# A change to a kernel

A Trainium2 kernel in raw Bass. Each change is traced through the code before it is run; then its result is given, and at the end why.

## The inputs

From the reference program:

~~~python
kernel_name = 'mk_xattn_ffn_d1_seqx_r8_71bc03'
~~~

The reference program's inputs, by name, type and shape:

~~~text
x: float32 [16, 128, 128]
ctx_1024: float32 [16, 128, 128]
L0_xattn_Wq: float32 [8, 64]
L0_xattn_bq: float32 [64]
L0_xattn_Wk: float32 [8, 64]
L0_xattn_bk: float32 [64]
L0_xattn_Wv: float32 [8, 64]
L0_xattn_bv: float32 [64]
L0_xattn_Wo: float32 [1024, 128]
L0_xattn_bo: float32 [128]
L0_ffn_router_w: float32 [128, 8]
L0_ffn_wv: float32 [8, 128, 512]
L0_ffn_sv: float32 [8, 1, 512]
L0_ffn_w: float32 [8, 128, 512]
L0_ffn_s: float32 [8, 1, 512]
L0_ffn_w1: float32 [8, 512, 128]
L0_ffn_s1: float32 [8, 1, 128]
~~~

## The kernel

This version passes the check below. Parts that the changes do not touch are left out, as marked.

~~~python
import math
from contextlib import ExitStack
import concourse.bass as bass
from concourse import mybir
ALU = mybir.AluOpType
ACT = mybir.ActivationFunctionType
AX_X = mybir.AxisListType.X
F32 = mybir.dt.float32
I32 = mybir.dt.int32
U32 = mybir.dt.uint32
P = 128
NT = 16
G = 4
NG = NT // G
H = 16
HD = 8
# ... lines 17 to 37 left out
SENT = TILES - KEPT
# ... lines 39 to 44 left out
XB = 18
EPS = 1e-5
SCALE = DK ** -0.5
def xattn_moe_kernel(nc, x, ctx, Wq, bq, Wk, bk, Wv, bv, Wo, bo, router_w, wv, sv, w, s, w1, s1, out):
    stack = ExitStack()
    with stack:
        def sb(name, shape, dt=F32):
            return stack.enter_context(nc.sbuf_tensor(name, shape, dt))
        def sem(name):
            return stack.enter_context(nc.semaphore(name))
        bank = [stack.enter_context(nc.psum_tensor(f"bank{i}", [P, 512], F32)) for i in range(8)]
        halves = {"at": 256}
        def in_bank7(*shape):
            many = 1
            for n in shape:
                many *= n
            at = slice(halves["at"], halves["at"] + many)
            halves["at"] += many
            assert halves["at"] <= 512
            if len(shape) == 1:
                return bank[7][:, at]
            return bank[7][:, at].rearrange("p (a b) -> p a b", a=shape[0])
        expert_col, best = in_bank7(G, E), in_bank7(G)
        r_sum, r_inv, place = in_bank7(G), in_bank7(G), in_bank7(TOP, G)
        routed = nc.dram_tensor("routed", [ROWS, ROWW], F32, kind="Internal").ap()
        expert_out = nc.dram_tensor("expert_out", [TOP * TOKENS, P], F32, kind="Internal").ap()
        ident = sb("ident", [P, P])
        ones = sb("ones", [P, P])
        before = sb("before", [P, P])
        head_mask = sb("head_mask", [P, H])
        minus_half = sb("minus_half", [P, NT])
        eps = sb("eps", [P, NT])
        pause_dve, pause_act = sb("pause_dve", [P, 2]), sb("pause_act", [P, 1])
        expert_no = sb("expert_no", [P, G, E])
        keep = sb("keep", [P, E, G + 1])
        tile_edges = sb("tile_edges", [P, E, NT])
        tile_no = sb("tile_no", [P, TILES, E])
        pad_rows = sb("pad_rows", [P, G, ROWW])
        q9 = sb("q9", [HD + 1, DK])
        k9 = sb("k9", [HD + 1, DK])
        v9 = sb("v9", [HD + 1, 2 * DK])
        qT = sb("qT", [DK, HD + 1])
        kT = sb("kT", [DK, HD + 1])
        vT = sb("vT", [P, HD + 1])
        qT_rep = sb("qT_rep", [DK, H, HD])
        bq_rep = sb("bq_rep", [DK, P])
        wv2 = sb("wv2", [P, 2 * HD + 1])
        wo_sb = sb("wo_sb", [P, HD, P])
        out_bias = sb("out_bias", [HD + 1, P])
        bias_col = sb("bias_col", [P, 1])
        o_projT = sb("o_projT", [P, P])
        out_biasT = sb("out_biasT", [P, HD])
        q_proj = sb("q_proj", [P, HD + 1, H])
        wq_sum = sb("wq_sum", [DK, 1])
        o_proj = sb("o_proj", [P, P])
        router = sb("router", [P, E])
        x_sb = sb("x_sb", [P, NT, P])
        ctx_sb = sb("ctx_sb", [P, NT, P])
        ctx_ig = sb("ctx_ig", [P, NT, HD, H])
        stats = sb("stats", [P, NT, 6])
        mv = sb("mv", [P, NT, 2])
        rstd = sb("rstd", [P, NT])
        shift = sb("shift", [P, NT])
        vtmp = sb("vtmp", [P, NT])
# ... lines 109 to 114 stand in the diff
        probs = sb("probs", [P, 2, H, H])
        rowsum = sb("rowsum", [P, 2, H])
        rowinv = sb("rowinv", [P, 2, H])
        pv = sb("pv", [P, 2, H, H, HD])
        zT = sb("zT", [P, 2, P])
        mv2 = sb("mv2", [P, NT, 2])
        vtmp2 = sb("vtmp2", [P, G])
        centre2 = sb("centre2", [P, G])
        root_p = sb("root_p", [P, G])
        sum2 = sb("sum2", [P, NT])
        squares = sb("squares", [P, 2, P])
        rstd2 = sb("rstd2", [P, G])
        shift2 = sb("shift2", [P, G])
        rows_of = [sb(f"rows{b}", [P, G, TOP, ROWW]) for b in range(3)]
        dest = sb("dest", [P, NT, TOP])
        gates_of = [sb(f"gates{b}", [P, G, TOP]) for b in range(3)]
        xn2 = sb("xn2", [P, G, P])
        xn2T = sb("xn2T", [P, G, P])
        top8 = sb("top8", [P, G, E])
        order = sb("order", [P, G, E], U32)
        r2 = sb("r2", [P, G, E + TOP])
        r3 = sb("r3", [P, G, E + TOP])
        pick = sb("pick", [P, TOP, G, E])
        picked_of = [sb(f"picked{b}", [P, E, G + 1]) for b in range(2)]
        runs = sb("runs", [P, E, G + 1])
        slot_of = sb("slot_of", [P, TOP, G, E])
        pos_of = [sb(f"pos{b}", [P, TOP, G], I32) for b in range(3)]
        over = sb("over", [P, E, NT])
        n_tiles = sb("n_tiles", [P, E])
        tile_end = sb("tile_end", [P, E])
        jump = sb("jump", [P, E])
        passed = sb("passed", [P, TILES, E])
        jumps = sb("jumps", [P, TILES, E])
        tile_e = sb("tile_e", [P, TILES])
        tile_row = sb("tile_row", [P, TILES])
        w_off = sb("w_off", [P, TILES], I32)
        s_off = sb("s_off", [P, TILES], I32)
        row_off = sb("row_off", [P, TILES], I32)
        early_end = sb("early_end", [P, 1 + E])
        early = sb("early", [P, (LEVELS + 1) * E + 1])
        ends = sb("ends", [P, LEVELS, E])
        jump_left = sb("jump_left", [P, E])
        next_region = sb("next_region", [P, LEVELS, E])
        in_turned = {"at": 0}
        def after_attention(*shape):
            many = math.prod(shape)
            at = slice(in_turned["at"], in_turned["at"] + many)
            in_turned["at"] += many
            assert in_turned["at"] <= NT * P
            flat_ctx = ctx_ig[:, :, :, :].rearrange("p t i h -> p (t i h)")
            axes = "abc"[:len(shape)]
            return flat_ctx[:, at].rearrange(f"p ({' '.join(axes)}) -> p {' '.join(axes)}", **dict(zip(axes, shape)))
        passed2 = after_attention(LEFT, LEVELS * E)
        jumps2 = after_attention(LEFT, LEVELS * E)
        over2 = after_attention(LEVELS, E, NT)
        n_tiles2 = sb("n_tiles2", [P, LEVELS, E])
        tile_end2 = sb("tile_end2", [P, LEVELS * E])
        jump2 = sb("jump2", [P, LEVELS, E])
        laps = sb("laps", [P, LEFT])
        left_no = sb("left_no", [P, LEFT])
        g_sb = sb("g_sb", [P, E * F])
        v_sb = sb("v_sb", [P, E * F])
        g_scale = sb("g_scale", [P, E * F])
        w1_sb = sb("w1_sb", [P, E * F])
        xs = sb("xs", [P, XB, ROWW])
        xsT = sb("xsT", [P, 2, P])
        g_tile = sb("g_tile", [P, 2, F])
        v_tile = sb("v_tile", [P, 2, F])
        yo = sb("yo", [P, XB, P])
        token_rows = sb("token_rows", [P, LAST * P + 1])
        kept_dest = sb("kept_dest", [P, KEPT])
        not_before = after_attention(LAST * P + 1)
        whose = ctx_sb[:, 0:KEPT * LAST, :].rearrange("p (n m) d -> p n (m d)", n=KEPT)
        sv_rows = sb("sv_rows", [E * FC, P])
        sv_col = sb("sv_col", [P, E * FC])
        s1_sb = wo_sb[:, :, :].rearrange("p c n -> p (c n)")
        act_sb = sb("act_sb", [P, 2, F])
        hid = sb("hid", [P, 2, F])
        xs_i = xs[:, :, :].bitcast(I32)
        got = [pv[:, g // 2, (g % 2) * HD:(g % 2 + 1) * HD, :, :].rearrange("p g h i -> p (g h i)")
               for g in range(NG)]
        fin = qk[:, :, :, :].rearrange("p a (q i) s -> p (a q) (i s)", q=2)
        ld_small, ld_wo, ld_bo, ld_router, ld_sv = (sem(n) for n in (
            "ld_small", "ld_wo", "ld_bo", "ld_router", "ld_sv"))
        ld_x = [sem(f"ld_x{g}") for g in range(NG)]
        ld_ctx = [sem(f"ld_ctx{g}") for g in range(NG)]
        ld_wv, ld_wg, ld_gs, ld_w1, ld_s1 = (sem(n) for n in ("ld_wv", "ld_wg", "ld_gs", "ld_w1", "ld_s1"))
        pool_set = sem("pool_set")
        setup_pe, setup_dve, setup_step = sem("setup_pe"), sem("setup_dve"), sem("setup_step")
        ln1_mv, ln1_rstd, ln1_shift = sem("ln1_mv"), sem("ln1_rstd"), sem("ln1_shift")
        ln1_eps, ln1_centre = sem("ln1_eps"), sem("ln1_centre")
# ... lines 206 to 212 stand in the diff
        pv_pool, pv_dve = sem("pv_pool"), sem("pv_dve")
        zT_psum, zT_ready, o_psum, x2_ready = (sem(n) for n in ("zT_psum", "zT_ready", "o_psum", "x2_ready"))
        sv_ready, bias_psum = sem("sv_ready"), sem("bias_psum")
        w1_scaled = sem("w1_scaled")
        mean2_ready = sem("mean2_ready")
        mv2_ready, eps2_ready, rstd2_ready, centre2_ready, shift2_ready = (
            sem(n) for n in ("mv2_ready", "eps2_ready", "rstd2_ready", "centre2_ready", "shift2_ready"))
        xn2_ready, carry_ready, meta_ready = sem("xn2_ready"), sem("carry_ready"), sem("meta_ready")
        rows_ready, xn2T_psum, xn2T_ready, logits_psum = (
            sem(n) for n in ("rows_ready", "xn2T_psum", "xn2T_ready", "logits_psum"))
        logits_shifted, logits_exp, picked_ready, gates_ready, rank_psum, pos_ready = (
            sem(n) for n in ("logits_shifted", "logits_exp", "picked_ready", "gates_ready", "rank_psum", "pos_ready"))
        route_step = sem("route_step")
        scattered = [[sem(f"scattered{g}_{b}") for b in range(2)] for g in range(NG)]
        counts_psum, counts_read, table_step, early_ready, mid_ready, table_ready, spared = (
            sem(n) for n in ("counts_psum", "counts_read", "table_step", "early_ready", "mid_ready", "table_ready", "spared"))
        pool_table, left_ready = sem("pool_table"), sem("left_ready")
        prefilled = [sem(f"prefilled{g}") for g in range(NG)]
        xs_loaded = [sem(f"xs_loaded{b}") for b in range(XB)]
        y_sent = [sem(f"y_sent{b}") for b in range(XB)]
        xsT_psum, xsT_ready, gate_psum, val_psum = (
            sem(n) for n in ("xsT_psum", "xsT_ready", "gate_psum", "val_psum"))
        g_tile_ready, v_tile_ready = sem("g_tile_ready"), sem("v_tile_ready")
        act_ready, hid_ready, y_psum, yo_ready = (sem(n) for n in ("act_ready", "hid_ready", "y_psum", "yo_ready"))
        CHUNKS = [(0, 4), (4, 4), (8, 4), (12, 2), (14, 2)]
        AFTER = (0, 0, 0, 1, 2)
        assert all(t0 + many <= DONE[a] for (t0, many), a in zip(CHUNKS, AFTER)) and CHUNKS[-1][0] == DONE[-2]
        got_rows = [sem(f"got_rows{n}") for n in range(len(CHUNKS))]
        pair_sum, fin_ready, stored = sem("pair_sum"), sem("fin_ready"), sem("stored")
        cleared, tokens_set, token_step, whose_ready, kept_psum = (
            sem(n) for n in ("cleared", "tokens_set", "token_step", "whose_ready", "kept_psum"))
        POOL_SET, EPS_SET = 17, 8
        SHARES = {3: 4, 6: 8, 7: 6, 10: 8, 11: 6}
        assert sum(SHARES.values()) == E * FC
        AHEAD = 2
        POOL_KEYS = 11
        NORM, LOGITS, PLACES = 6, 7, 8
        EARLY_TABLE = EARLY_G * G + 3
        POOL_TILES = NT - 2
        def sends(n):
            return {9: 2, 10: 3, 11: 5, 12: G * TOP} if n < EARLY_G - 1 else {9: 2, 11: G * TOP}
        def tile_at(g, j, lag):
            t = g * G + (AHEAD + j - lag)
            if isinstance(t, int) and not 0 <= t < NT:
                return None
            return t, (AHEAD + j - lag) % 2
        def quarter_of(j, lag):
            return (AHEAD + j - lag) % G
        def q_bank(b):
            return bank[1 + 4 * b]
        def group_at(g, j, lag):
            if (AHEAD + j - lag) % G:
                return None
            n = g + (AHEAD + j - lag) // G
            return None if isinstance(n, int) and not 0 <= n < NG else (n,)
        def picked_at(n):
            return picked_of[n % 2][:, :, 1:].rearrange("p e t -> p t e")
        def carry_at(n):
            return picked_of[n % 2][:, :, 0]
# ... lines 272 to 275 left out
        def first_on(t):
            return not isinstance(t, int) or t >= 1
# ... lines 278 to 280 left out
        def values(eng, t, b, g0, g1):
            many = g1 - g0
            keys = ctx_sb[:, t, :].rearrange("p (g i) -> p g i", g=H)
            return eng.tensor_tensor(pv[:, b, g0:g1, :, :],
                                     probs[:, b, :, g0:g1].rearrange("p h g -> p g h").unsqueeze(3).to_broadcast([P, many, H, HD]),
                                     keys[:, g0:g1, :].unsqueeze(2).to_broadcast([P, many, H, HD]), ALU.mult)
# ... lines 287 to 315 left out
        def experts_of(eng, table, at, many):
            table(eng.tensor_tensor_scan(tile_end[:, :], ones[:, 0:E], n_tiles[:, :], 0.0, ALU.mult, ALU.add))
            table(eng.tensor_tensor(passed[:, 0:many, :], tile_no[:, 0:many, :],
                                    tile_end[:, :].unsqueeze(1).to_broadcast([P, many, E]), ALU.is_ge))
# ... lines 320 to 322 left out
        def jumps_of(eng, table, at, many):
            table(eng.tensor_tensor(jumps[:, 0:many, :], passed[:, 0:many, :],
                                    jump[:, :].unsqueeze(1).to_broadcast([P, many, E]), ALU.mult))
            table(eng.tensor_reduce(tile_row[:, at], jumps[:, 0:many, :], AX_X, ALU.add))
        def pair_of(n):
            t0, many = CHUNKS[n]
            first = t0 % G * P
            part = fin[:, t0 // G, first:first + many * P].rearrange("p (t d) -> p t d", t=many)
            return got_of(t0, many).rearrange("p t (k d) -> p t k d", k=TOP), part, x_sb[:, t0:t0 + many, :]
        twice = lambda w: w.unsqueeze(1).to_broadcast([w.shape[0], 2, DK])
        SMALL = ((q9[0:HD, :], Wq), (k9[0:HD, :], Wk), (q9[HD:HD + 1, :], bq.unsqueeze(0)),
                 (v9[0:HD, :].rearrange("p (a v) -> p a v", a=2), twice(Wv)), (k9[HD:HD + 1, :], bk.unsqueeze(0)),
                 (v9[HD:HD + 1, :].rearrange("p (a v) -> p a v", a=2), twice(bv.unsqueeze(0))))
        out_rows = out.rearrange("t p d -> p t d")
        with nc.Block() as block:
            @block.sync
            def _(sp):
# ... lines 340 to 364 left out
                for n in range(NG):
                    rows = blocks[:, n * G * P:(n + 1) * G * P, :].rearrange("e (p r) w -> p e (r w)", p=P)
                    sp.dma_start(rows, pad_rows[:, :, :].rearrange("p r w -> p (r w)").unsqueeze(1).to_broadcast([P, E, G * ROWW])).then_inc(
# ... lines 368 to 407 left out
            def _(pool):
# ... lines 409 to 414 left out
                built(pool.memset(ident[:, :], 0.0))
                built(pool.affine_select(out=ident[:, :], in_=ident[:, :], compare_op=ALU.not_equal, fill=1.0,
                                         base=0, pattern=[[-1, P]], channel_multiplier=1))
                built(pool.memset(head_mask[:, :], SCALE))
                built(pool.affine_select(out=head_mask[:, :], in_=head_mask[:, :], compare_op=ALU.is_ge, fill=0.0,
                                         base=0, pattern=[[-HD, H]], channel_multiplier=1))
                built(pool.affine_select(out=head_mask[:, :], in_=head_mask[:, :], compare_op=ALU.is_ge, fill=0.0,
                                         base=HD - 1, pattern=[[HD, H]], channel_multiplier=-1))
# ... lines 423 to 471 left out
                def step(g, j):
                    if a := group_at(g, j, NORM):
                        second_rstd(a[0])
                    a = tile_at(g, j, 1)
# ... lines 476 to 527 left out
                second_rstd(NG - 1, 0, G - 1, NG)
                scatters(NG - 2, 2, 4)
                second_rstd(NG - 1, G - 1, G, NG + 1)
                scatters(NG - 2, 4, 6)
                left_table(True)
                scatters(NG - 2, 6, G * TOP)
                scatters(NG - 1, 0, G * TOP)
                def owners(n):
                    c = (SENT + n) % XB
                    pool.wait_ge(xs_loaded[c], 16 * ((SENT + n) // XB + 1))
                    pool.tensor_copy(kept_dest[:, n:n + 1], xs_i[:, c, P:P + 1]).then_inc(token_step, 1)
                    pool.wait_ge(token_step, 2 * n + 1)
                    if n:
                        pool.wait_ge(whose_ready, n)
                    pool.tensor_scalar(not_before[:, :], token_rows[:, :], kept_dest[:, n:n + 1], 0.0,
                                       ALU.subtract, ALU.is_le).then_inc(token_step, 1)
                    pool.wait_ge(token_step, 2 * n + 2)
                    pool.tensor_tensor(whose[:, n, :], not_before[:, 0:LAST * P], not_before[:, 1:],
                                       ALU.subtract).then_inc(whose_ready, 1)
                pool.wait_ge(cleared, 16)
                pool.wait_ge(tokens_set, 1)
                for t in range(SENT):
                    pool.wait_ge(yo_ready, t + 1)
                    if t >= 2:
                        pool.wait_ge(y_sent[(t - 2) % XB], 16 * ((t - 2) // XB + 1))
                    pool.indirect_dma_start(
                        out=expert_out[:, :],
                        out_offset=bass.IndirectOffsetOnAxis(ap=xs_i[:, t % XB, P:P + 1], axis=0),
                        in_=yo[:, t % XB, :], in_offset=None,
                        bounds_check=last_dest, oob_is_err=False).then_inc(y_sent[t % XB], 16)
                    if 0 <= t - OWNERS < KEPT:
                        owners(t - OWNERS)
            @block.scalar
            def _(act):
                act.sem_inc(xn2T_ready, 1)
                act.sem_inc(rows_ready, TOP)
                for to, frm in SMALL[0::2]:
                    act.dma_start(to, frm).then_inc(ld_small, 16)
                act.wait_ge(pool_set, EPS_SET)
                nc.scalar.activation(pause_act[:, :], eps[:, 0:1], ACT.Identity)
                act.dma_start(wo_sb[:, :, :], Wo.rearrange("(c p) n -> p c n", p=P)).then_inc(ld_wo, 16)
                act.dma_start(out_bias[HD:HD + 1, :], bo.unsqueeze(0)).then_inc(ld_bo, 16)
                act.dma_start(sv_rows[:, :], sv.rearrange("e a (c p) -> (e a c) p", p=P)).then_inc(ld_sv, 16)
                act.dma_start(router[:, :], router_w).then_inc(ld_router, 16)
                def turn(g):
                    at = slice(g * G, g * G + G)
                    act.wait_ge(ld_ctx[g], 16)
                    nc.scalar.copy(ctx_ig[:, at, :, :],
                                   ctx_sb[:, at, :].rearrange("p t (h i) -> p t i h", h=H)).then_inc(ctx_turned, 1)
                def load_gelu():
                    nc.scalar.activation(pause_act[:, :], eps[:, 0:1], ACT.Gelu_apprx_tanh)
                def step(g, j):
                    if a := tile_at(g, j, 1):
                        exponentials(a[0])
                    if a := tile_at(g, j, 3):
                        residual(a[0])
                        second_mean(a[0])
                        second_squares(a[0])
                    if a := group_at(g, j, LOGITS):
                        normed(a[0], G // 2)
                    if a := tile_at(g, j, 0):
                        t, b = a
                        act.wait_ge(sT_psum, t + 1)
                        if first_on(t):
                            act.wait_ge(s_psum, t)
                        nc.scalar.copy(scoresT[:, :, :].rearrange("p c t -> p (c t)"),
                                       bank[2][:, 0:2 * P]).then_inc(sT_ready, 1)
                    for n, turns in enumerate(((-1, 0), (-1, 3), (0, 0), (0, 1))):
                        if (g, j) == turns:
                            turn(n)
                    if a := group_at(g, j, LOGITS):
                        turned(a[0])
                    if a := group_at(g, j, PLACES):
                        logits_exponentials(a[0])
                        rows_but_gates(a[0])
                    if a := tile_at(g, j, -2):
# ... lines 604 to 611 stand in the diff
                        normed(a[0], 0, G // 2)
                    if a := tile_at(g, j, 2):
                        z_turned(a[0])
                    if a := tile_at(g, j, -3):
                        first_normed(a[0])
                    if a := group_at(g, j, PLACES):
                        gates_in(a[0])
                def value_scales(now):
                    if now == min(SHARES):
                        act.wait_ge(ld_w1, 16)
                        act.wait_ge(sv_ready, 1)
                    first = sum(SHARES[n] for n in SHARES if n < now)
                    for c in range(first, first + SHARES[now]):
                        chunk = w1_sb[:, c * P:c * P + P]
                        nc.scalar.activation(chunk, chunk, ACT.Copy, scale=sv_col[:, c:c + 1]).then_inc(w1_scaled, 1)
                def first_normed(t):
                    if t % G == 0:
                        act.wait_ge(ln1_shift, t // G + 1)
                    if second_on(t):
                        act.wait_ge(xnT_psum, t - 1)
                    nc.scalar.activation(xn[:, t % 2, :], x_sb[:, t, :], ACT.Identity, scale=rstd[:, t:t + 1],
                                         bias=shift[:, t:t + 1]).then_inc(xn_ready, 1)
                def z_turned(t):
                    if t == 0:
                        act.wait_ge(bias_psum, 1)
                        nc.scalar.copy(bias_col[:, :], bank[6][:, 64:65])
                    act.wait_ge(zT_psum, t + 1)
                    if second_on(t):
                        act.wait_ge(o_psum, t - 1)
                    nc.scalar.copy(zT[:, t % 2, :], bank[4][:, 0:P]).then_inc(zT_ready, 1)
                def residual(t):
                    act.wait_ge(o_psum, t + 1)
                    nc.scalar.activation(x_sb[:, t, :], bank[4][:, P:2 * P], ACT.Copy,
                                         accum_out=sum2[:, t:t + 1]).then_inc(x2_ready, 1)
                def second_mean(t):
                    act.wait_ge(x2_ready, t + 1)
                    nc.scalar.activation(mv2[:, t, 0:1], sum2[:, t:t + 1], ACT.Copy,
                                         scale=-float(P) ** -1.5).then_inc(mean2_ready, 1)
                def second_squares(t):
                    act.wait_ge(mean2_ready, t + 1)
                    nc.scalar.activation(squares[:, t % 2, :], x_sb[:, t, :], ACT.Square, scale=float(P) ** -0.5,
                                         bias=mv2[:, t, 0:1], accum_out=mv2[:, t, 1:2]).then_inc(mv2_ready, 1)
                def gates_in(n):
                    rows, gates = rows_of[set_of(n)], gates_of[set_of(n)]
                    act.wait_ge(gates_ready, n + 1)
                    nc.scalar.copy(rows[:, :, :, P + 1], gates[:, :, :]).then_inc(meta_ready, 1)
                def exponentials(t):
                    act.wait_ge(s_shifted, t + 1)
                    if second_on(t):
                        act.wait_ge(pv_pool, t - 1)
                        act.wait_ge(pv_dve, t - 1)
                    nc.scalar.activation(probs[:, t % 2, :, :], shifted[:, t % 2, :, :], ACT.Exp).then_inc(p_ready, 1)
                def normed(n, first=0, end=G, done=None):
                    act.wait_ge(shift2_ready, n + 1 if done is None else done)
                    act.wait_ge(rows_ready, (n + 1) * TOP)
                    act.wait_ge(xn2T_psum, n + 1)
                    for m in range(first, end):
                        t = n * G + m
                        nc.scalar.activation(xn2[:, m, :], x_sb[:, t, :], ACT.Identity, scale=rstd2[:, m:m + 1],
                                             bias=shift2[:, m:m + 1]).then_inc(xn2_ready, 1)
                def turned(n):
                    act.wait_ge(xn2T_psum, n + 2)
                    act.wait_ge(logits_psum, n + 1)
                    nc.scalar.copy(xn2T[:, :, :].rearrange("p t n -> p (t n)"), bank[6][:, :]).then_inc(xn2T_ready, 1)
                def rows_but_gates(n):
# ... lines 677 to 681 left out
                    for k in range(TOP):
                        nc.scalar.copy(rows[:, :, k, 0:P], xn2[:, :, :]).then_inc(rows_ready, 1)
                    nc.scalar.copy(rows_i[:, :, :, P], dest[:, bass.ds(n * G, G), :]).then_inc(meta_ready, 1)
# ... lines 685 to 687 left out
                def value_weights(t, c):
# ... lines 689 to 698 left out
                    nc.scalar.copy(v_tile[:, c % 2, :], v_sb[:, bass.ds(at, F)]).then_inc(v_tile_ready, 1)
                def rows_turned(t, c):
                    act.wait_ge(xsT_psum, t + 1)
                    nc.scalar.copy(xsT[:, c % 2, :], bank[0][:, 0:P]).then_inc(xsT_ready, 1)
# ... lines 703 to 744 left out
                gelu(2, 2)
                normed(NG - 1, G - 1, G, NG + 1)
                rows_turned(4, 4)
                turned(NG - 1)
                value_weights(4, 4)
                gelu(3, 3)
                logits_exponentials(NG - 1)
                load_gelu()
                rows_turned(5, 5)
                value_weights(5, 5)
                gelu(4, 4)
                rows_but_gates(NG - 1)
                rows_turned(6, 6)
                value_weights(6, 6)
                gelu(5, 5)
                gates_in(NG - 1)
                ffn_steps(act, ffn, 4)
                for n, (t0, many) in enumerate(CHUNKS[:-1]):
                    act.wait_ge(fin_ready, n + 1)
                    act.dma_start(out_rows[:, t0:t0 + many, :], x_sb[:, t0:t0 + many, :]).then_inc(stored, 16)
            @block.tensor
            def _(pe):
                pe.sem_inc(logits_psum, 1)
                pe.sem_inc(xn2T_psum, 1)
                def keep_warm(many, at=bank[7]):
                    for _ in range(many):
                        nc.tensor.matmul(at[:, 0:P], ident[:, :], ident[:, :], start=True, stop=True)
                pe.wait_ge(pool_set, 2)
                keep_warm(9)
                pe.wait_ge(ld_small, 16 * len(SMALL))
                nc.tensor.transpose(bank[0][0:DK, 0:HD + 1], q9[:, :], ident[0:HD + 1, 0:HD + 1])
                nc.tensor.transpose(bank[0][0:DK, 16:17 + HD], k9[:, :], ident[0:HD + 1, 0:HD + 1])
                nc.tensor.transpose(bank[0][:, 32:33 + HD], v9[:, :], ident[0:HD + 1, 0:HD + 1]).then_inc(setup_pe, 1)
                keep_warm(6)
                pe.wait_ge(setup_dve, 1)
                nc.tensor.matmul(bank[1][:, 0:HD + 1], qT_rep[:, :, :].rearrange("p h i -> p (h i)"), kT[:, :],
                                 start=True, stop=True)
                nc.tensor.matmul(bank[1][:, 16:17 + HD], bq_rep[:, :], kT[:, :], start=True, stop=True).then_inc(setup_pe, 1)
                keep_warm(4)
                pe.wait_ge(setup_dve, 2)
                def value_product():
                    pe.wait_ge(ld_sv, 16)
                    nc.tensor.transpose(bank[6][:, 0:E * FC], sv_rows[:, :], ident[0:E * FC, 0:E * FC])
                    pe.wait_ge(ld_wo, 16)
                    many = 2 * HD + 1
                    for c in range(HD):
                        mm = nc.tensor.matmul(bank[4][:, c * many:(c + 1) * many], wo_sb[:, c, :], wv2[:, :],
                                              start=True, stop=True)
                    mm.then_inc(setup_pe, 1)
                def value_turned():
                    pe.wait_ge(setup_dve, 4)
                    nc.tensor.transpose(bank[7][:, 0:P], o_projT[:, :], ident[:, :])
                    nc.tensor.transpose(bank[7][0:HD, P:2 * P], out_biasT[:, :], ident[:, :]).then_inc(setup_pe, 1)
                def step(g, j):
                    t_now = g * G + j
                    if a := tile_at(g, j, -1):
                        t, b = a
                        pe.wait_ge(xnT_ready, t + 1)
                        if second_on(t):
# ... lines 804 to 811 stand in the diff
                    if a := tile_at(g, j, -2):
                        t, b = a
                        pe.wait_ge(xn_ready, t + 1)
                        if first_on(t):
                            pe.wait_ge(xnT_ready, t)
                        nc.tensor.transpose(bank[0][:, 0:P], xn[:, b, :], ident[:, :]).then_inc(xnT_psum, 1)
                        if isinstance(t, int) and t < 2:
                            keep_warm(2)
                    if a := tile_at(g, j, 0):
# ... lines 821 to 841 stand in the diff
                        value_sum(a[0])
# ... lines 843 to 851 stand in the diff
                    if a := tile_at(g, j, 2):
                        output_sum(a[0])
                    if t_now == EARLY_TABLE:
                        counts(EARLY_G)
                    if isinstance(g, int) and (g, j) == (-1, 3):
                        value_turned()
                    if isinstance(g, int) and (g, j) == (0, G - 1):
                        pe.wait_ge(ld_router, 16)
                def value_sum(t):
                    if not first_on(t):
                        pe.wait_ge(sv_ready, 1)
                        pe.wait_ge(ld_bo, 16)
                        nc.tensor.matmul(bank[6][:, 64:65], out_bias[:, :], ones[0:HD + 1, 0:1],
                                         start=True, stop=True).then_inc(bias_psum, 1)
                    pe.wait_ge(pv_dve, t + 1)
                    if t < POOL_TILES:
                        pe.wait_ge(pv_pool, t + 1)
                    if first_on(t):
                        pe.wait_ge(x2_ready, t)
                    for key in range(H):
                        if t == NT - 1 and key == H // 2:
                            pe.wait_ge(pv_dve, NT + 1)
                        mm = nc.tensor.matmul(bank[4][:, 0:P], pv[:, t % 2, key, :, :].rearrange("p h i -> p (h i)"), ident[:, :],
                                              start=(key == 0), stop=(key == H - 1), is_transpose=True)
                    mm.then_inc(zT_psum, 1)
                def output_sum(t):
                    pe.wait_ge(zT_ready, t + 1)
                    o = bank[4][:, P:2 * P]
                    nc.tensor.matmul(o, zT[:, t % 2, :], o_proj[:, :], start=True, stop=False)
                    nc.tensor.matmul(o, bias_col[:, :].to_broadcast([P, P]), ident[:, :], start=False, stop=False,
                                     is_transpose=True)
                    nc.tensor.matmul(o, ident[:, :], x_sb[:, t, :], start=False, stop=True).then_inc(o_psum, 1)
                def second_turn(n):
                    pe.wait_ge(xn2T_ready, n + 1)
                    for m in range(G):
                        pe.wait_ge(xn2_ready, n * G + (m + 1))
                        mm = nc.tensor.transpose(bank[6][:, m * P:m * P + P], xn2[:, m, :], ident[:, :])
                    mm.then_inc(xn2T_psum, 1)
                def router_product(n):
                    pe.wait_ge(xn2T_ready, n + 2)
                    pe.wait_ge(pos_ready, n + 1)
                    if n >= EARLY_G:
                        pe.wait_ge(counts_read, n - EARLY_G + 1)
                    for m in range(G):
                        mm = nc.tensor.matmul(bank[7][:, m * E:m * E + E], xn2T[:, m, :], router[:, :],
                                              start=True, stop=True)
                    mm.then_inc(logits_psum, 1)
                def places(n):
                    pe.wait_ge(picked_ready, n + 1)
                    rank = bank[7][:, 64:64 + G * E]
                    nc.tensor.matmul(rank, before[:, :], picked_at(n), start=True, stop=False)
                    nc.tensor.matmul(rank, ones[:, :], runs[:, :, 0:G].rearrange("p e t -> p t e"),
                                     start=False, stop=True).then_inc(rank_psum, 1)
                def counts(groups):
                    pe.wait_ge(carry_ready, groups)
                    pe.wait_ge(pos_ready, groups + 1)
                    if groups == NG:
                        nc.tensor.matmul(bank[7][:, 128:128 + LEVELS * E], ones[:, :],
                                         runs[:, :, 0:G + 1:G // (LEVELS - 1)].rearrange("p e t -> p t e"),
# ... lines 911 to 918 left out
                def turn_rows(t, c, r):
                    pe.wait_ge(xs_loaded[c % XB], uses(r, c) * 16)
                    if first_on(t):
                        pe.wait_ge(xsT_ready, t)
                    nc.tensor.transpose(bank[0][:, 0:P], xs[:, c % XB, 0:P], ident[:, :]).then_inc(xsT_psum, 1)
                def products(t, c, ahead=True, halves=(0, 1)):
# ... lines 925 to 929 left out
                    elif t == 0:
                        pe.wait_ge(s_shifted, NT)
                    elif t == 1:
                        pe.wait_ge(x2_ready, NT)
                    for half in halves:
                        psum, weights, ready = ((bank[1 + c % 2], g_tile, gate_psum), (bank[3 + c % 2], v_tile, val_psum))[half]
                        for n in range(FC):
                            mm = nc.tensor.matmul(psum[:, n * P:n * P + P], weights[:, c % 2, n * P:n * P + P],
                                                  xsT[:, c % 2, :], start=True, stop=True)
                        mm.then_inc(ready, 1)
                    if ahead:
                        found[c] = weights_of(t, c)
                def down(t, c):
# ... lines 943 to 952 left out
                    for n in range(FC):
                        mm = nc.tensor.matmul(y_bank(t, c)[:, 0:P], hid[:, c % 2, n * P:n * P + P],
                                              w1_sb[:, bass.ds(y_at + n * P, P)], start=(n == 0), stop=(n == FC - 1))
                    mm.then_inc(y_psum, 1)
# ... lines 957 to 994 left out
                nc.tensor.matmul(bank[7][:, 0:LAST * P], ident[:, :], x_sb[:, DONE[-2]:, :].rearrange("p t d -> p (t d)"),
                                 start=True, stop=False)
                for n in range(KEPT):
                    pe.wait_ge(whose_ready, n + 1)
                    pe.wait_ge(yo_ready, SENT + n + 1)
                    for m in range(LAST):
                        mm = nc.tensor.matmul(bank[7][:, m * P:m * P + P], whose[:, n, m * P:m * P + P], yo[:, (SENT + n) % XB, :],
                                              start=False, stop=(n == KEPT - 1 and m == LAST - 1))
                mm.then_inc(kept_psum, 1)
            @block.vector
            def _(dve):
# ... lines 1006 to 1028 left out
                small(v.tensor_copy(qT_rep[:, :, :], bank[0][0:DK, 0:HD].unsqueeze(1).to_broadcast([DK, H, HD])))
                small(v.tensor_reduce(wq_sum[:, :], bank[0][0:DK, 0:HD], AX_X, ALU.add))
                small(v.tensor_scalar(bq_rep[:, :], bank[0][0:DK, HD:HD + 1].to_broadcast([DK, P]), wq_sum[:, 0:1], None,
# ... lines 1032 to 1042 left out
                small(v.tensor_tensor(q_proj[:, :, :], bank[1][:, 0:HD + 1].unsqueeze(2).to_broadcast([P, HD + 1, H]),
                                      head_mask[:, :].unsqueeze(1).to_broadcast([P, HD + 1, H]), ALU.mult))
                v.scalar_tensor_tensor(q_proj[:, :, :], bank[1][:, 16:17 + HD].unsqueeze(2).to_broadcast([P, HD + 1, H]),
                                       SCALE / P, q_proj[:, :, :], ALU.mult, ALU.add).then_inc(setup_dve, 1)
# ... lines 1047 to 1060 left out
                def step(g, j):
                    if a := tile_at(g, j, 0):
# ... lines 1063 to 1065 left out
                        dve.wait_ge(q_psum, t + 1)
                        if second_on(t):
                            dve.wait_ge(sT_psum, t - 1)
                        v.tensor_tensor(qk[:, b, :, :].rearrange("p i (h g) -> p i h g", h=H),
                                        q_bank(b)[:, 0:P].rearrange("p (i h) -> p i h", i=HD).unsqueeze(3).to_broadcast([P, HD, H, H]),
                                        ctx_ig[:, t, :, :].unsqueeze(2).to_broadcast([P, HD, H, H]),
                                        ALU.mult).then_inc(qk_ready, 1)
                    if a := tile_at(g, j, 1):
# ... lines 1074 to 1082 left out
                    if a := tile_at(g, j, 2):
                        value_share(a[0])
                    if a := tile_at(g, j, 1):
# ... lines 1086 to 1090 left out
                def maximum(t):
                    b = t % 2
                    dve.wait_ge(s_psum, t + 1)
                    scores = bank[3][:, 0:H * H].rearrange("p (h g) -> p h g", h=H)
# ... lines 1095 to 1098 left out
                    v.tensor_tensor(shifted[:, b, :, :], scores,
                                    neg_max[:, b, :].unsqueeze(2).to_broadcast([P, H, H]), ALU.add).then_inc(s_shifted, 1)
                def value_share(t, first=POOL_KEYS, end=H):
# ... lines 1102 to 1105 left out
                def normalise(t):
# ... lines 1107 to 1112 left out
                    v.tensor_tensor(probs[:, b, :, :], probs[:, b, :, :],
                                    rowinv[:, b, :].unsqueeze(2).to_broadcast([P, H, H]), ALU.mult).then_inc(p_normed, 1)
                def wide(x):
                    return x.unsqueeze(2).to_broadcast
# ... lines 1117 to 1131 left out
                def ranked(n):
# ... lines 1133 to 1136 left out
                    v.tensor_tensor(pick[:, :, :, :], expert_col.unsqueeze(1).to_broadcast([P, TOP, G, E]),
                                    order[:, :, 0:TOP].rearrange("p t k -> p k t").unsqueeze(3).to_broadcast([P, TOP, G, E]),
# ... lines 1139 to 1148 left out
                def positions(n):
# ... lines 1150 to 1156 left out
                    v.tensor_tensor(slot_of[:, :, :, :], pick[:, :, :, :],
                                    rank.unsqueeze(1).to_broadcast([P, TOP, G, E]), ALU.mult).then_inc(route_step, 1)
# ... lines 1159 to 1173 left out
                def early_counts():
                    dve.wait_ge(counts_psum, 1)
                    v.tensor_tensor(over[:, :, 0:most], in_bank.unsqueeze(2).to_broadcast([P, E, most]),
# ... lines 1177 to 1187 left out
                def mid_table():
                    dve.wait_ge(counts_psum, 2)
                    dve.wait_ge(left_ready, 1)
                    v.tensor_tensor(over[:, :, 0:MID_G * G], in_bank.unsqueeze(2).to_broadcast([P, E, MID_G * G]),
# ... lines 1192 to 1203 left out
                def late_ends():
                    dve.wait_ge(counts_psum, 3)
                    dve.wait_ge(left_ready, 2)
                    table(v.tensor_tensor(over2[:, :, :, :].rearrange("p a e t -> p (a e) t"),
                                          bank[7][:, 128:128 + LEVELS * E].unsqueeze(2).to_broadcast([P, LEVELS * E, NT]),
                                          tile_edges[:, :, :].unsqueeze(1).to_broadcast([P, LEVELS, E, NT]), ALU.is_gt))
# ... lines 1210 to 1216 left out
                def late_passed():
                    table(v.tensor_tensor(passed2[:, :, :], tile_no[:, 0:LEFT, 0].unsqueeze(2).to_broadcast([P, LEFT, LEVELS * E]),
                                          tile_end2[:, :].unsqueeze(1).to_broadcast([P, LEFT, LEVELS * E]), ALU.is_ge))
# ... lines 1220 to 1224 left out
                def late_offsets():
                    table(v.tensor_tensor(jumps2[:, :, :], passed2[:, :, :],
                                          flat(jump2[:, :, :]).unsqueeze(1).to_broadcast([P, LEFT, LEVELS * E]), ALU.mult))
# ... lines 1228 to 1272 left out
                value_share(NT - 1, 0, H // 2)
                value_share(NT - 1, H // 2)
# ... lines 1275 to 1296 left out
                def add_pairs(n):
                    two, part, _ = pair_of(n)
                    dve.wait_ge(got_rows[n], 16)
                    v.tensor_tensor(part, two[:, :, 0, :], two[:, :, 1, :], ALU.add).then_inc(pair_sum, 1)
                def add_rows(n):
                    _, part, at = pair_of(n)
                    dve.wait_ge(pair_sum, n + 1)
                    v.tensor_tensor(at, at, part, ALU.add).then_inc(fin_ready, 1)
# ... lines 1305 to 1310 left out
                _, part, at = pair_of(4)
                dve.wait_ge(pair_sum, len(CHUNKS))
                dve.wait_ge(kept_psum, 1)
                v.tensor_tensor(at, part, bank[7][:, 0:LAST * P].rearrange("p (t d) -> p t d", t=LAST), ALU.add).then_inc(fin_ready, 1)
# ... lines 1315 to 1334 left out
    got = tuple(r.results[0][f"out_{i}_dram"] for i in range(len(_OUTS)))
    return got[0]
~~~

## The check

Each version is built for the chip and then run in the instruction-level simulator with its race detector on. The run must end, and the outputs must be finite and agree with the reference within bounds. A version can fail by a data race, a semaphore race, a deadlock, NaN or inf, wrong values, a read of memory that it has not written, or a refusal by the build. The simulator fills memory that was never written with NaN and refuses most reads of bytes that still belong to an earlier tile.

## Change 1, to the kernel above

~~~diff
--- before.py
+++ after.py
@@ -109,6 +109,7 @@
         xn = sb("xn", [P, 2, P])
         xnT = sb("xnT", [P, G, P])
         qk = sb("qk", [P, 2, HD, H * H])
+        key_bias = sb("key_bias", [P, 2, H])
         neg_max = sb("neg_max", [P, 2, H])
         scoresT = sb("scoresT", [P, 2, P])
         shifted = sb("shifted", [P, 2, H, H])
@@ -206,7 +207,7 @@
         ln1_stats = sem("ln1_stats")
         ctx_turned = sem("ctx_turned")
         xn_ready, xnT_psum, xnT_ready = sem("xn_ready"), sem("xnT_psum"), sem("xnT_ready")
-        q_psum, qk_ready = sem("q_psum"), sem("qk_ready")
+        q_psum, qk_ready, bias_ready = sem("q_psum"), sem("qk_ready"), sem("bias_ready")
         sT_psum, sT_ready = sem("sT_psum"), sem("sT_ready")
         s_psum, max_ready, s_shifted = sem("s_psum"), sem("max_ready"), sem("s_shifted")
         p_ready, sum_ready, inv_ready, p_normed = (sem(n) for n in ("p_ready", "sum_ready", "inv_ready", "p_normed"))
@@ -604,8 +605,12 @@
                         t, b = a
                         act.wait_ge(xnT_psum, t + 1)
                         if t >= G:
-                            act.wait_ge(s_psum, t - (G - 1))
+                            act.wait_ge(q_psum, t - (G - 1))
                         nc.scalar.copy(xnT[:, quarter_of(j, -2), :], bank[0][:, 0:P]).then_inc(xnT_ready, 1)
+                    if a := tile_at(g, j, -1):
+                        t, b = a
+                        act.wait_ge(q_psum, t + 1)
+                        nc.scalar.copy(key_bias[:, b, :], q_bank(b)[:, P:P + H]).then_inc(bias_ready, 1)
                     if g * G + j in SHARES:
                         value_scales(g * G + j)
                     if a := group_at(g, j, NORM):
@@ -804,8 +809,8 @@
                             pe.wait_ge(qk_ready, t - 1)
                         elif t == 0:
                             pe.wait_ge(setup_dve, 3)
-                        nc.tensor.matmul(q_bank(b)[:, 0:P], xnT[:, quarter_of(j, -1), :],
-                                         q_proj[:, 0:HD, :].rearrange("p i h -> p (i h)"),
+                        nc.tensor.matmul(q_bank(b)[:, 0:P + H], xnT[:, quarter_of(j, -1), :],
+                                         q_proj[:, :, :].rearrange("p i h -> p (i h)"),
                                          start=True, stop=True).then_inc(q_psum, 1)
                     if isinstance(g, int) and (g, j) == (-1, AHEAD):
                         value_product()
@@ -821,21 +826,19 @@
                         t, b = a
                         if first_on(t):
                             pe.wait_ge(sT_ready, t)
+                        pe.wait_ge(bias_ready, t + 1)
                         pe.wait_ge(qk_ready, t + 1)
                         for c in range(2):
                             part = bank[2][:, c * P:(c + 1) * P]
+                            heads = key_bias[:, b, c * H // 2:(c + 1) * H // 2]
+                            nc.tensor.matmul(part, heads.unsqueeze(2).to_broadcast([P, H // 2, H]), ident[:, :],
+                                             start=True, stop=False, is_transpose=True)
                             for i in range(HD):
                                 mm = nc.tensor.matmul(part, qk[:, b, i, c * P:(c + 1) * P], ident[:, :],
-                                                      start=(i == 0), stop=(i == HD - 1), is_transpose=True)
+                                                      start=False, stop=(i == HD - 1), is_transpose=True)
                         mm.then_inc(sT_psum, 1)
                     if a := group_at(g, j, LOGITS):
                         second_turn(a[0])
-                    if a := tile_at(g, j, 0):
-                        t, b = a
-                        if first_on(t):
-                            pe.wait_ge(s_shifted, t)
-                        nc.tensor.matmul(bank[3][:, 0:H * H], xnT[:, quarter_of(j, 0), :],
-                                         q_proj[:, HD, :].unsqueeze(2).to_broadcast([P, H, H]), start=True, stop=False)
                     if a := group_at(g, j, PLACES):
                         places(a[0])
                     if a := tile_at(g, j, 2):
@@ -843,9 +846,11 @@
                     if a := tile_at(g, j, 0):
                         t, b = a
                         pe.wait_ge(sT_ready, t + 1)
+                        if first_on(t):
+                            pe.wait_ge(s_shifted, t)
                         for c in range(2):
                             mm = nc.tensor.matmul(bank[3][:, c * P:(c + 1) * P], scoresT[:, c, :], ident[:, :],
-                                                  start=False, stop=(c == 1), is_transpose=True)
+                                                  start=True, stop=True, is_transpose=True)
                         mm.then_inc(s_psum, 1)
                     if a := group_at(g, j, LOGITS):
                         router_product(a[0])
~~~

### Trace

1. The diff, hunk by hunk:
   - New SBUF tile `key_bias` [P, 2, H], 128 bytes per partition.
   - New semaphore `bias_ready`.
   - ScalarE's guard before writing `xnT` changes from `s_psum` to `q_psum`. A new ScalarE copy goes from `q_bank(b)[:, P:P+H]` to `key_bias[:, b, :]`, for the tile at lag -1.
   - The q matmul widens from 128 to 144 columns, in bank 1 or 5.
   - The bank 2 group gains a wait on `bias_ready` and an opening transpose of broadcast `key_bias`. The `i` loop then uses `start=False`.
   - The bias matmul into bank 3 goes, with its `s_shifted` wait.
   - The bank 3 transposes become `start=True, stop=True`, and the `s_shifted` wait reappears before them.

2. Arithmetic. The removed matmul put `q_proj[:, HD, h]` times xn into column h*16+g of bank 3. Now column 128+h of the q product holds that value per token.
   - `q_proj[:, :, :]` flattens as (i h), so i = 8 gives columns 128..143, which is the slice read.
   - For c=0 the heads are 0..7, since `c * H // 2` is 0 and `(c + 1) * H // 2` is 8. For c=1 they are 8..15.
   - The broadcast [P, 8, 16] repeats each head 16 times, so transposed row h*16+g carries head h.
   - `qk` is stored with "(h g)", h outer, so row order agrees. The bias is added once per score.

3. Does the new accumulation group keep its partial sums? In bank 2 the c=0 opener has `start=True`, and eight fp32 transposes then add. The c=1 opener clears the bank's bits but not its data, as the Trainium skill's PSUM page states, and c=0 is complete by then. In bank 3 each half is written once with `start=True`; nothing accumulates, so c=1's clear harms nothing.

4. Operand legality. 144 fp32 columns are 576 bytes, inside a 2 KiB bank. The stationary operand is [P, 8, 16] with a zero step, 128 columns. `bias_col[:, :].to_broadcast([P, P])` is already a zero-step stationary operand under `is_transpose=True`; the new one has one more free dimension because a broadcast cannot be flattened. Dim 0 still steps one partition. Whether the builder accepts the extra dimension is not shown by a printed line. ScalarE may read PSUM and write SBUF, so the copy is legal.

5. `xnT` reuse. Tile t goes to quarter t%4, last used by tile t-4. With the bias matmul gone, its printed reader is the q matmul. The wait `q_psum >= t-3` means the q matmul of tile t-4 has completed: at t=4 the value is 1 (tile 0), at t=15 it is 12 (tile 11). The weaker wait covers the only remaining reader.

6. `key_bias` reuse. Could ScalarE overwrite slot b for tile t while TensorE reads it for t-2? ScalarE waits `q_psum >= t+1`. In TensorE's order, the q matmul of t (lag -1) is in the step after the bank 2 transposes of t-2 (lag 0). MATMULs complete in program order, so `q_psum = t+1` puts those reads in the past. For tile 2, `q_psum = 3` follows tile 0's transposes.

7. `q_bank` reuse. The q matmul of t overwrites the bank of t-2. VectorE's read is covered by `pe.wait_ge(qk_ready, t - 1)`. ScalarE's read has no wait at that spot, but one step earlier TensorE ran lag 0 for t-2, where `pe.wait_ge(bias_ready, t + 1)` required t-1 for that tile. Tile 2 therefore follows `bias_ready >= 1`, and tile 15 follows `bias_ready >= 14`. The later FFN matmuls into bank 1 come after `bias_ready >= 16` in the same queue.

8. The removed block took a `s_shifted >= t` wait with it. The next bank 3 write is the transpose pair, and the same wait now stands just before it, so VectorE's reading of the previous scores is still finished first.

9. Deadlock. Take the step whose lag 0 tile is 5.
   - TensorE first issues q for tile 6, needing `xnT_ready >= 7` (ScalarE, previous step) and `qk_ready >= 5` (tile 4).
   - Its lag 0 then needs `bias_ready >= 6`, raised by ScalarE's previous step.
   - ScalarE in this step copies `scoresT` after `sT_psum >= 6`, copies `xnT` for tile 7, then waits `q_psum >= 7`, issued at the top of TensorE's step.

   First trip: step (-1, 1) gives t=0. TensorE waits `setup_dve >= 3`, whose printed `q_proj` work follows the second `setup_pe` and not this ScalarE copy. Last trip: t=15 at g*G+j = 12, consumed at 13. No cycle appears in the printed lines.

10. Bank sharing by two readers. For tile t, ScalarE reads columns 128..143 of `q_bank(b)` after `q_psum >= t+1`; VectorE reads columns 0..127 after the same value. Nothing printed orders these reads. The Trainium skill's PSUM page says ScalarE and VectorE reads of one bank and quadrant at the same time collide on silicon, disjoint columns and read-against-read included. This is a real hazard on the chip.
    - In memory terms they are two reads, with no overlap in bytes and no write, so an ordinary race rule does not fire. Whether the detector counts two readers as a bank conflict is not shown.
    - The schedule tends to separate them: ScalarE copies tile t in the step before VectorE's `qk` for t. That is a tendency, not an order.

11. Values and initialisation. Each `key_bias` slot is written before TensorE reads it, by the `bias_ready` wait. `bias_ready` has one incrementing engine, in order, and is never cleared. Growth is 128 bytes; the SBUF total cannot be formed from the printed lines.

12. Weighing. Arithmetic, slot reuse, group flags and waits all close. The riskiest new access is ScalarE's read of `q_bank(b)`. Against TensorE's later write it is closed by `pe.wait_ge(bias_ready, t + 1)`; against VectorE's simultaneous read nothing closes it, so a data race report over the bank is the first alternative. A builder refusal of the 3-D stationary operand is the second. As no write conflicts, a pass is the likelier result.

Verdict before the run: it passes the check (chance of passing: 68 in 100).

### Result

The version was refused by the build.

~~~text
AssertionError: matmul: the stationary operand (lhsT) lowers to [[32, 128], [1, 8], [0, 16]], which must be a [K, M] pattern with exactly one free dimension (got 3 dims including the partition dim); slice or rearrange lhsT so its free dims merge (the compiler back end: "RHS AP can only have one free dimension")
  line 1338, in kernel: xattn_moe_kernel(nc, *args)
  line 770, in xattn_moe_kernel: @block.tensor
  line 970, in _: step(t // G, t % G)
  line 834, in step: nc.tensor.matmul(part, heads.unsqueeze(2).to_broadcast([P, H // 2, H]), ident[:, :],
~~~

## Trying a fix

The message refuses a stationary operand that lowers to [[32, 128], [1, 8], [0, 16]]. Line 834 builds it: `heads` is 8 columns of `key_bias`, whose row is 2 * H = 32 elements, and `unsqueeze(2).to_broadcast([P, H // 2, H])` adds a zero step of 16. Steps 1 and 0 cannot merge, so two free dimensions remain where one is allowed; trace step 4 had left this open. The opener that the change added is the fault. `bias_col` is one repeated column and has one free dimension. A repair can repeat each head 16 times outside the stationary operand. Expanding `key_bias` would cost 1920 more bytes per partition, with an unknown total. The earlier kernel already took such a broadcast as the moving operand into bank 3, so `ident` becomes stationary there and opens that group; bank 2 opens again at i = 0.

~~~diff
--- before.py
+++ after.py
@@ -831,10 +831,7 @@
                         for c in range(2):
                             part = bank[2][:, c * P:(c + 1) * P]
-                            heads = key_bias[:, b, c * H // 2:(c + 1) * H // 2]
-                            nc.tensor.matmul(part, heads.unsqueeze(2).to_broadcast([P, H // 2, H]), ident[:, :],
-                                             start=True, stop=False, is_transpose=True)
                             for i in range(HD):
                                 mm = nc.tensor.matmul(part, qk[:, b, i, c * P:(c + 1) * P], ident[:, :],
-                                                      start=False, stop=(i == HD - 1), is_transpose=True)
+                                                      start=(i == 0), stop=(i == HD - 1), is_transpose=True)
                         mm.then_inc(sT_psum, 1)
                     if a := group_at(g, j, LOGITS):
@@ -849,7 +846,9 @@
                         if first_on(t):
                             pe.wait_ge(s_shifted, t)
+                        nc.tensor.matmul(bank[3][:, 0:H * H], ident[:, :],
+                                         key_bias[:, b, :].unsqueeze(2).to_broadcast([P, H, H]), start=True, stop=False)
                         for c in range(2):
                             mm = nc.tensor.matmul(bank[3][:, c * P:(c + 1) * P], scoresT[:, c, :], ident[:, :],
-                                                  start=True, stop=True, is_transpose=True)
+                                                  start=False, stop=(c == 1), is_transpose=True)
                         mm.then_inc(s_psum, 1)
                     if a := group_at(g, j, LOGITS):
~~~

The stationary operand is now plain `ident`, and the broadcast is moving. `ident` times `key_bias` puts head h in columns h*16 to h*16+15, and both transposes add to it without clearing bits. The `bias_ready` wait stands earlier in the same queue, and slot reuse still follows through `q_psum`. No semaphore count or space changes. The remaining risk is the pair of unordered reads of `q_bank(b)` by ScalarE and VectorE, if the detector counts them; a pass is likelier. Chance of passing: 84 in 100.

The patched version failed with a data race.

~~~text
PsumBankConflict: PSUM bank conflict (core 0): Activation READ(bank1) and the earlier DVE READ(bank1) both use PSUM bank 1, partitions 0-31, and nothing orders them: the earlier instruction is DVE instruction #33 and engine Activation is only synchronized with DVE instructions through #24. Two engines may not access one 2048-byte PSUM bank within the same 32-partition quadrant at the same time, reads included and whether or not their bytes overlap (here partitions 0-127 on DVE and 0-127 on Activation): the bank is one single-ported RAM per partition and the hardware does not arbitrate. On trn2 the NEFF runs to completion and NRT reports TRAINIUM_NC_ERROR_TYPE_PSUM_COLLISION (NRT_EXEC_COMPLETED_WITH_ERR, code 1004), a colliding read can return corrupted data and a colliding Activation or DVE write is mostly dropped; measured for every pairing of a PE write, an Activation read or write and a DVE read or write in one block, clean across quadrants and across banks. Order the two with a semaphore wait, or put them on different banks. (neuron-cc's scheduler fences such pairs, in a pass con
~~~

### A second try, on top of the first

The build now accepts the kernel, so the stationary-operand fault is gone, and a second fault that the refusal had hidden shows. It is the one found in trace step 10: Activation READ(bank1) is the `key_bias` copy, and DVE READ(bank1), instruction #33, is likely the `qk` product of the same tile. Both wait for `q_psum` to reach t + 1, neither waits for the other's read of that tile, and Activation is synchronized with DVE through #24 only. Across tiles t and t + 2, `pe.wait_ge(qk_ready, t - 1)` orders them already. The message is cut after the neuron-cc remark. A repair can order the pair within a tile. ScalarE raises `bias_ready` one step before VectorE forms `qk`, so the wait belongs on VectorE; a ScalarE wait on `qk_ready` would hold its step for VectorE's next one. One line covers banks 1 and 5.

~~~diff
--- before.py
+++ after.py
@@ -1069,4 +1069,5 @@
                             dve.wait_ge(ctx_turned, 1 if t == 0 else NG)
                         dve.wait_ge(q_psum, t + 1)
+                        dve.wait_ge(bias_ready, t + 1)
                         if second_on(t):
                             dve.wait_ge(sT_psum, t - 1)
~~~

ScalarE's copy of tile t now ends before VectorE reads that bank, and the next copy from the bank follows `qk_ready` through TensorE's q matmul. `bias_ready` reaches 16 for the 16 tiles, so every wait can be met. The new edge could close a cycle only if ScalarE's earlier work needed VectorE's later work; the printed lines show none, though left-out routing lines limit that reading. A further hidden bank conflict is less likely than a pass. Chance of passing: 85 in 100.

The patched version passed the check.

The run confirms both mends: no refusal or bank conflict is left. The patched version was not run on a chip. The patch cures both faults. It gives up adding the bias in bank 2: bank 3 opens with a matmul again, now fed by `key_bias`. VectorE's `qk` product now waits for ScalarE's copy, so those two reads no longer overlap.

## Why change 1 failed

These two free dimensions merge only if the outer step equals the inner step times the inner count. Here that product is 0 × 16 = 0 against an outer step of 1. The one-dimension rule for the stationary operand comes from the build's assertion, raised before any simulation. Before the change the head broadcast was a moving operand.

The second rule is PSUM's: two engines may not access one bank in the same 32-partition quadrant at once, two reads included. Before the change the printed reader of the q product in `q_bank(b)` was VectorE alone.

On a chip. The build refuses this version, so no program exists and nothing reaches a chip.

The trace in hindsight. Step 4 went wrong. It saw that "the new one has one more free dimension because a broadcast cannot be flattened", then left acceptance as "not shown by a printed line", and step 12 ranked it second. The printed code pointed the other way: `qT_rep` and `pv` are flattened with `rearrange` before they serve as stationary operands. The removed matmul passed `q_proj[:, HD, :].unsqueeze(2).to_broadcast([P, H, H])` in the moving place, which was no precedent for the stationary one.

Step 10 rightly found nothing ordering ScalarE's and VectorE's reads of `q_bank(b)`. Its remark that an ordinary race rule does not fire holds for the bytes, but it left open whether the check counts two readers. Step 12 erred in leaning to a pass because "no write conflicts": once the refusal was mended, the check reported two reads as a bank conflict. The report names the DVE read as the earlier one, so the tendency in step 10 for ScalarE to copy first did not hold there. Reading columns 128 to 143 while VectorE reads 0 to 127 is no protection, and neither is a copy placed one step earlier. The patched version orders them with `dve.wait_ge(bias_ready, t + 1)`.

To carry over. When a change puts a broadcast into a matmul's stationary operand, write out its step and count pairs and check that the free dimensions merge into one; a broadcast accepted as the moving operand is no precedent. When it gives a second engine access to a PSUM bank in the same 32-partition quadrant, find the wait that orders the two accesses, even where both are reads and their columns are disjoint.
